# A change to a kernel

A Trainium2 kernel in raw Bass. Each change is traced through the code before it is run; then its result is given, and at the end why.

## The inputs

The reference program's inputs, by name, type and shape:

~~~text
x: float32 [6250, 128]
src: int32 [200000]
dst: int32 [200000]
edge_type_32: int32 [200000]
edge_weight: float32 [200000]
edge_weight1: float32 [200000, 1]
L0_gnn_W1: float32 [128, 256]
L0_gnn_b1: float32 [128]
L0_gnn_W2: float32 [128, 256]
L0_gnn_b2: float32 [128]
L1_gnn_weight: float32 [8, 128, 128]
L1_gnn_w_comp: float32 [32, 8]
L1_gnn_bias_param: float32 [128]
~~~

## The kernel

This version passes the check below. Parts that the changes do not touch are left out, as marked.

~~~python
import numpy as np
import concourse.bass as bass
from concourse import mybir
from contextlib import ExitStack
P = 128
N, E, D = 6250, 200000, 128
RELS, BASES = 32, 8
NBLK = -(-N // P)
NPAD = NBLK * P
NFULL = N // P
NREST = N - NFULL * P
HI = NPAD // P
# ... lines 13 to 52 left out
CHUNKS = []
for first, sizes, bank0 in PASSES:
    at = first
    for c, nb in enumerate(sizes):
        CHUNKS.append((at, nb, bank0 + c))
        at += nb
PASS_CHUNKS = [range(0, 4), range(4, 7), range(7, 10), range(10, 13)]
# ... lines 60 to 74 left out
UNIT = {u: n for n, u in enumerate(UNITS)}
UNIT_END = [max(n for n, u in enumerate(UNITS) if u[0] == step) + 1 for step in range(STEPS)]
# ... lines 77 to 87 left out
HALF, QUART = 8, 4
# ... lines 89 to 91 left out
def regular(nc, flag, x, src, dst, etype, w, w1, lin1, b1, lin2, b2, Wrel, wcomp, brel, out):
    with ExitStack() as ctx:
        def sb(name, shape, dt=F32):
            return ctx.enter_context(nc.sbuf_tensor(name, shape, dt))
        def sem(name):
            return nc.alloc_semaphore(name=name)
# ... lines 98 to 103 left out
        X = sb("X", [P, NBLK, D])
        XT = sb("XT", [P, NPAD])
        H1 = sb("H1", [P, NBLK, D])
# ... lines 107 to 110 left out
        ident = sb("ident", [P, P])
        ident_h = sb("ident_h", [P, P], F16)
        ones = sb("ones", [P, P])
        iota = sb("iota", [P, P])
        vwin = sb("vwin", [P, 3, WBLK])
        cnt = sb("cnt", [P, 4, WBLK])
        idx1 = sb("idx1", [P, WBLK], I32)
        idx2 = sb("idx2", [P, WBLK], I32)
        hc = sb("hc", [P, TBLK])
# ... lines 120 to 127 stand in the diff
        st = sb("st", [P, 2, 8, 4])
        bn = sb("bn", [P, 2, 4, 6])
        mv = sb("mv", [P, 2, 4, 2])
        arena = sb("arena", [P, 22912])
        def cut(at, n):
            return arena[:, at:at + n]
        h1_flat = H1[:].rearrange("p a b -> p (a b)")
# ... lines 135 to 156 left out
        NATS, NATE, NATN = (XT[:, j * TBLK * P:(j + 1) * TBLK * P].rearrange("p (k c) -> p k c", c=P) for j in range(3))
        wtmp = XT[:, 4992:5504].rearrange("p (j c) -> p j c", c=D)
# ... lines 159 to 161 left out
        NT = [cut(16256 + j * 512, 512) for j in range(2)]
        HR = [cut(17280 + j * 512, 512) for j in range(2)]
        HY = [cut(18304 + j * 512, 512) for j in range(2)]
        SQ = cut(19328, 512)
# ... lines 166 to 200 left out
        PS = ctx.enter_context(nc.psum_tensor("PS", [P, 8 * 512], F32))
        def bank(b, n=512, off=0):
            return PS[:, b * 512 + off:b * 512 + off + n]
# ... lines 204 to 210 left out
        s_small = sem("weights_loaded")
# ... lines 212 to 253 left out
        s_rs = sem("weight_sums_spread")
        s_rw = sem("weight_sums_inverted")
        s_ng = sem("neighbours_scaled")
        s_node = sem("nodes_multiplied")
# ... lines 258 to 264 stand in the diff
        s_y = sem("residual_added")
        s_var = sem("variances_made")
        s_std = sem("deviation_rooted")
        s_ln = sem("normalized")
# ... lines 269 to 299 left out
        s_sortcp = sem("sorted_copied")
        s_srow = sem("source_rows_spread")
        s_st2 = sem("sources_marked")
        s_gs = sem("sources_multiplied")
        s_gc = sem("sources_copied")
# ... lines 305 to 311 stand in the diff
            return bass.AP(t.tensor, first, [[P, P], [P * P, 12], [1, n]])
        def rows(t, b0, nb):
# ... lines 314 to 319 stand in the diff
        def _(sp):
            NATDi, NATD2i = NATD.bitcast(I32), NATD2.bitcast(I32)
            def natural(to, t, loaded):
                sp.dma_start(to[:, 0:12, :], blocks_of(t, 0, P)).then_inc(loaded, 16)
                sp.dma_start(to[0:TAIL, 12, :], tiles_of(t, 12 * P * P, TAIL, P)).then_inc(loaded, 16)
                sp.dma_start(to[TAIL:TAIL + 1, 12, 0:HALF_TILE], tiles_of(t, WHOLE * P, 1, HALF_TILE)).then_inc(loaded, 16)
# ... lines 326 to 340 left out
            sp.dma_start(NATD2i[:, 0:12, :], blocks_of(dst, P, P)).then_inc(s_nat2, 16)
            sp.dma_start(NATD2i[0:TAIL - 1, 12, :], tiles_of(dst, P + 12 * P * P, TAIL - 1, P)).then_inc(s_nat2, 16)
            sp.dma_start(NATD2i[TAIL - 1:TAIL, 12, 0:HALF_TILE], tiles_of(dst, WHOLE * P, 1, HALF_TILE)).then_inc(s_nat2, 16)
            natural(NATE.bitcast(I32), etype, s_nat)
# ... lines 345 to 357 stand in the diff
            sp.dma_start(X[0:NREST, NFULL, :], x[NFULL * P:N, :]).then_inc(s_x, 16)
            for n in range(NWIN // BATCH):
                sp.wait_ge(s_ev, (BATCH // GROUP) * (n + 1))
                sp.dma_start(A_d[n * BATCH:(n + 1) * BATCH].rearrange("w q c -> q w c"),
# ... lines 362 to 365 left out
            for l in range(2):
                for p, (at, sizes, bank0) in enumerate(PASSES):
# ... lines 368 to 374 left out
            for c, at, nb in normal_chunks():
                sp.wait_ge(s_ln, c + 1)
                sp.dma_start(rows(x1_d, at, nb), X[:, at:at + nb, :]).then_inc(s_x1, 16)
            for m, c in enumerate(OUT_ORDER):
                at, nb = OUT_CHUNKS[c]
                sp.wait_ge(s_ln, len(CHUNKS) + m + 1)
                if at + nb <= NFULL:
                    sp.dma_start(rows(out, at, nb), HY[m % 2][:, 0:nb * P].rearrange("p (b c) -> p b c", c=D)).then_inc(s_out[m % 2], 16)
                else:
                    sp.dma_start(out[NFULL * P:N, :], HY[m % 2][0:NREST, 0:D]).then_inc(s_out[m % 2], 16)
# ... lines 385 to 387 left out
        def _(pool):
# ... lines 389 to 395 left out
            nc.gpsimd.memset(ident[:], 1.0).then_inc(s_ident, 1)
# ... lines 397 to 399 left out
            nc.gpsimd.affine_select(out=ident[:], in_=ident[:], compare_op=ALU.is_equal, fill=0.0, base=0,
                                    pattern=[[1, P]], channel_multiplier=-1).then_inc(s_ident, 1)
            nc.gpsimd.memset(X[:, NFULL, :], 0.0).then_inc(s_pre, 1)
# ... lines 403 to 449 left out
            pool.wait_ge(s_x1, 16 * len(CHUNKS))
# ... lines 451 to 457 left out
        def _(act):
            act.wait_ge(s_heads, TBLK)
            for b in range(4):
                n = min(512, TBLK * P - b * 512)
                nc.scalar.activation(HEADS[:, b * 512:b * 512 + n], bank(b, n), ACT.Copy).then_inc(s_headc, 1)
            act.wait_ge(s_natw, 48)
            nc.scalar.activation(REC_of[:, 2, :], NATW.rearrange("p k c -> p (k c)"), ACT.Copy).then_inc(s_recw, 1)
            act.wait_ge(s_win, 1)
            act.wait_ge(s_headc, 4)
            for k in range(BY_SIGN, WBLK):
                if k > BY_SIGN:
                    act.wait_ge(s_sign, k - BY_SIGN)
                nc.scalar.activation(SIGNS[:, 0:WHOLE + 1], HEADS[:, 0:WHOLE + 1], ACT.Sign, bias=vwin[:, 1, k:k + 1],
                                     accum_out=cnt[:, 0, k:k + 1]).then_inc(s_sign, 1)
            act.wait_ge(s_nat, 16 * 6)
            act.wait_ge(s_rec, 2)
            for area in (NATS, NATE):
                nc.scalar.activation(area, area.bitcast(I32), ACT.Copy).then_inc(s_natf, 1)
            act.wait_ge(s_wt, 1)
            nc.scalar.activation(WT_sb[:].rearrange("p a b -> p (a b)"), bank(7), ACT.Copy).then_inc(s_wtc, 1)
            def copied(k):
                n = windows_in(k)
                act.wait_ge(s_kt, k + 1)
                for j, t in enumerate((K1T, K2T, WWT)):
                    nc.scalar.activation(t[:, k * P:k * P + n], bank(6 + k % 2, n, j * P), ACT.Copy).then_inc(s_ktc, 1)
            def tiles(k):
                n = min(P, TILES - k * P)
                act.wait_ge(s_nt, k + 1)
                for j, t in ((0, SRC), (2, ET), (3, NORM)):
                    nc.scalar.activation(t[:, k * P:k * P + n], bank(5, n, j * P), ACT.Copy).then_inc(s_ntc, 1)
            def weighted(n, q):
                if q == 0:
                    act.wait_ge(s_hot, n + 1)
                for i in (range(0, 4), range(4, BY_ACT))[q]:
                    v, r = n * BATCH + i, n % 2 * BATCH + i
                    nc.scalar.activation(S1[:, r, :], S1[:, r, :], ACT.Copy, scale=WWT[:, v:v + 1]).then_inc(s_wa, 1)
# ... lines 494 to 496 left out
            for k in range(WBLK):
                if k + 1 < WBLK:
                    copied(k + 1)
                for i in range(windows_in(k) // GROUP):
# ... lines 501 to 507 left out
                    nc.scalar.activation(ST[0:M1, n % 3, q * GROUP * P:(q + 1) * GROUP * P],
                                         PS[0:M1, q * GROUP * P:(q + 1) * GROUP * P], ACT.Copy).then_inc(s_ev, 1)
                    if i == 4 and k < TBLK:
                        tiles(k)
            def x_copied(c):
                n = min(4, NBLK - 4 * c) * P
                act.wait_ge(s_xt, c + 1)
                nc.scalar.activation(XT[:, c * 512:c * 512 + n], bank(7, n), ACT.Copy).then_inc(s_xtc, 1)
            for a, t in enumerate((SRC, LOC, ET, NORM)):
# ... lines 517 to 520 left out
                nc.scalar.activation(R4[:, :, a], t[:, 0:REGION], ACT.Copy).then_inc(s_r4, 1)
            for c in range(TBLK):
                x_copied(c)
            act.wait_ge(s_tot, 1)
            nc.scalar.activation(TOTALS[:, :, 0], bank(7, CLASSES, 256), ACT.Copy).then_inc(s_totc, 1)
# ... lines 526 to 559 stand in the diff
                if s >= 1:
                    act.wait_ge(s_coef, s)
                if s in GROUP_AT:
                    nc.scalar.activation(RELT2[0:PER * RELS, :], bank(7, P, P)[0:PER * RELS, :], ACT.Copy)
                nc.scalar.activation(RELT, bank(6), ACT.Copy).then_inc(s_relc, 1)
            nch = len(CHUNKS)
            def rectified(m):
                at, nb = OUT_CHUNKS[OUT_ORDER[m]]
                act.wait_ge(s_add, added(OUT_AT[m]))
                nc.scalar.activation(HR[m % 2][:, 0:nb * P], reprT[:, cols(at, nb)], ACT.Relu, bias=bcol[:, 1:2]).then_inc(s_act, 1)
            def rooted(m):
# ... lines 571 to 573 left out
                nc.scalar.activation(st[:, h, 3, 0:nb], mv[:, h, 0:nb, 1], ACT.Sqrt, bias=eps_ln[:, 0:1]).then_inc(s_std, 1)
            relations(0)
            for s in range(STEPS):
# ... lines 577 to 580 left out
                for u in units_in(s):
                    n, (step, kind, i) = UNIT[u], u
                    act.wait_ge(s_u, n + 1)
                    if kind == "tile":
                        nc.scalar.activation(UB[s % 2][:, :, 4 * i * SPAN:4 * (i + 1) * SPAN].rearrange("p b (t j) -> p t b j", j=SPAN),
                                             bank(n % 2, 4 * BASIS).rearrange("p (t b j) -> p t b j", b=BASES, j=SPAN), ACT.Copy).then_inc(s_uc, 1)
                    else:
                        first = RING * SPAN + i * WIDE
                        nc.scalar.activation(UB[s % 2][:, :, first:first + WIDE],
                                             bank(n % 2, WIDE_BASIS).rearrange("p (b j) -> p b j", j=WIDE), ACT.Copy).then_inc(s_uc, 1)
                    if i == 0 and kind == "tile" and s in GROUP_AT:
# ... lines 592 to 595 left out
                        nc.scalar.activation(G2[q % 2].rearrange("p t c -> p (t c)"), bank(2, PER * D), ACT.Copy).then_inc(s_gc, 1)
# ... lines 597 to 604 left out
        def _(pe):
            pe.wait_ge(s_const, 2)
            pe.wait_ge(s_ident, 2)
            for k in range(TBLK):
                pe.wait_ge(s_diag, k + 1)
                nc.tensor.matmul(bank(k // 4, P, k % 4 * P), ones[:], DIAG[:, k, :], start=True, stop=True).then_inc(s_heads, 1)
            pe.wait_ge(s_iota, 1)
            nc.tensor.matmul(bank(4, P), ident[:], iota[:], start=True, stop=True).then_inc(s_num, 1)
            pe.wait_ge(s_small, N_SMALL)
# ... lines 614 to 618 left out
            def keys_transposed(k):
# ... lines 620 to 622 left out
                for j, a in enumerate((KEY[:, k % 2, :], GR[:, k % 3, 1, :], GR[:, k % 3, 2, :])):
                    last = nc.tensor.transpose(bank(6 + k % 2, P, j * P), a, ident[:])
                last.then_inc(s_kt, 1)
            def tiles_transposed(k):
# ... lines 627 to 629 left out
                for j, t in enumerate((NATS[:, k, :], NATD[:, k, 0:P], NATE[:, k, :], NATN[:, k, :])):
                    last = nc.tensor.transpose(bank(5, P, j * P), t, ident[:])
# ... lines 632 to 656 left out
            def x_transposed(c):
# ... lines 658 to 663 left out
                for j in range(min(4, NBLK - 4 * c)):
                    last = nc.tensor.transpose(bank(7, P, j * P), X[:, 4 * c + j, :], ident[:])
                last.then_inc(s_xt, 1)
            def weight_sums(c):
                p = [p for p in range(4) if c in PASS_CHUNKS[p]][0]
                at, nb, b = CHUNKS[c]
                off = (at - PASSES[p][0]) * P
                pe.wait_ge(s_acc, (p + 1) * NBLK)
                if c == 0:
                    pe.wait_ge(s_xtc, TBLK)
                else:
                    pe.wait_ge(s_h1T, c)
# ... lines 676 to 692 stand in the diff
                pe.wait_ge(s_xtc, TBLK)
                for j in range(CLASSES):
                    nc.tensor.matmul(bank(7, 1, 256 + j), MEMB[:, j, 0:P], ones[:, 0:1], start=True, stop=True)
                    last = nc.tensor.matmul(bank(7, 1, 256 + CLASSES + j)[0:REGION - P, :], MEMB[:, j, P:REGION], ones[:, 0:1], start=True, stop=True)
# ... lines 697 to 705 left out
            def sorted_transposed():
                pe.wait_ge(s_locn, 1)
                pe.wait_ge(s_sorted, 16)
                few = ident[0:GROUPS, 0:GROUPS]
# ... lines 710 to 714 left out
                nc.tensor.matmul(bank(7, 1, 500), ones[:], bad[:, 8:9], start=True, stop=True).then_inc(s_sortt, 1)
            for l in range(2):
                for p, (at, sizes, bank0) in enumerate(PASSES):
                    before = (l, p - 1) if p else (l - 1, 3)
                    for k in range(NBLK):
                        n = (l * 4 + p) * NBLK + k
                        pe.wait_ge(s_ld[n % 4], 16 * (n // 4 + 1))
                        if k == 0 and l * 4 + p >= 2:
                            done = sum(len(PASS_CHUNKS[j % 4]) for j in range(l * 4 + p - 1))
# ... lines 724 to 730 stand in the diff
                            pe.wait_ge(s_rankc, (CLASSES + 1) // 2)
                        off = 0
                        for c, nb in enumerate(sizes):
                            last = nc.tensor.matmul(bank(bank0 + c, nb * P), (X, H1)[l][:, k, :], AB[n % 4][:, off:off + nb * P],
# ... lines 735 to 744 left out
                            sorted_transposed()
                        if before[0] >= 0:
                            todo = list(PASS_CHUNKS[before[1]])
                            if before[0] == 0 and k % 4 == 1 and k // 4 < len(todo):
# ... lines 749 to 756 stand in the diff
                    pe.wait_ge(s_relc, s)
                if s in GROUP_AT:
                    pe.wait_ge(s_c, 2 * s)
                    pe.wait_ge(s_c2, groups_to(s - 1))
# ... lines 761 to 773 left out
            def source_rows(q):
                if q:
                    pe.wait_ge(s_st2, q)
                else:
                    pe.wait_ge(s_sortcp, 4)
                pe.wait_ge(s_y, len(CHUNKS) + transposed[0])
                nc.tensor.matmul(bank(3, PER * P), ident[0:GROUPS, q:q + 1].to_broadcast([GROUPS, P]), SRCN, start=True, stop=True).then_inc(s_srow, 1)
            def sources(q):
# ... lines 782 to 784 left out
                for c in range(PER):
                    for j in range(CLASS_BLOCKS):
                        last = nc.tensor.matmul(bank(2, D, c * D), ST2[q % 2][:, c, j, :], X[:, q // GROUP_CLASS * CLASS_BLOCKS + j, :],
# ... lines 788 to 818 left out
            def result_transposed(m):
                at, nb = OUT_CHUNKS[OUT_ORDER[m]]
                pe.wait_ge(s_act, m + 1)
                pe.wait_ge(s_y, len(CHUNKS) + m)
                pe.wait_ge(s_st2, groups_to(STEPS if m >= len(OUT_ORDER) - 2 else OUT_AT[m] + 4))
                for j in range(nb):
                    last = nc.tensor.transpose(bank(3, P, j * P), HR[m % 2][:, j * P:(j + 1) * P], ident[:])
# ... lines 826 to 831 stand in the diff
                if s + 1 < STEPS:
                    relations(s + 1)
                if s:
                    times_bases(s - 1)
# ... lines 836 to 850 left out
        def _(dve):
            n_chain = [0]
            def link(ins):
                n_chain[0] += 1
                ins.then_inc(s_dve, 1)
                dve.wait_ge(s_dve, n_chain[0])
            nc.vector.memset(ones[:], 1.0).then_inc(s_const, 1)
# ... lines 858 to 861 left out
            for k in range(TBLK):
                nc.vector.tensor_scalar(DIAG[:, k, :], ident[:], hc[:, k:k + 1], None, ALU.mult).then_inc(s_diag, 1)
            nc.vector.tensor_copy(NATD, NATD.bitcast(I32)).then_inc(s_natf, 1)
            dve.wait_ge(s_iota, 2)
            link(nc.vector.tensor_scalar(vwin[:, 2, :], vwin[:, 0, :], float(HI), None, ALU.mult))
            nc.vector.tensor_scalar(vwin[:, 1, :], vwin[:, 0, :], -1.0, 0.5, ALU.mult, ALU.add).then_inc(s_win, 1)
# ... lines 868 to 870 left out
            nc.vector.scalar_tensor_tensor(REC_of[:, 0, :].rearrange("p (k c) -> p k c", c=P), NATD[:, :, 0:P], float(HI),
                                           HI_AT.bitcast(I32).rearrange("p (k c) -> p k c", c=P), ALU.mult, ALU.add).then_inc(s_rec, 1)
            nc.vector.scalar_tensor_tensor(REC_of[:, 1, :], HI_AT.bitcast(I32), -float(P),
                                           NATS.rearrange("p k c -> p (k c)").bitcast(I32), ALU.mult, ALU.add).then_inc(s_rec, 1)
            link(nc.vector.tensor_copy(ident_h[:], ident[:]))
            dve.wait_ge(s_headc, 4)
            def compared(g):
                for k in ROW_GROUPS[g]:
                    link(nc.vector.tensor_scalar(JUNK[:, 0:WHOLE + 1], HEADS[:, 0:WHOLE + 1], vwin[:, 0, k:k + 1], None, ALU.is_lt, ALU.add,
                                                 accum_out=cnt[:, 0, k:k + 1]))
# ... lines 881 to 888 left out
            def offsets_found(g):
                ks = slice(ROW_GROUPS[g][0], ROW_GROUPS[g][-1] + 1)
                dve.wait_ge(s_row[g], 16 * len(ROW_GROUPS[g]))
                for k in ROW_GROUPS[g]:
                    link(nc.vector.tensor_scalar(COUNTED, DG[k], vwin[:, 0, k:k + 1], None, ALU.is_lt, ALU.add,
                                                 accum_out=cnt[:, 2, k:k + 1]))
# ... lines 895 to 928 left out
            def batch(n):
# ... lines 930 to 938 left out
                nc.vector.tensor_tensor(S1[:, rest, :], S1[:, rest, :],
                                        each(WWT, n)[:, BY_ACT:, :].to_broadcast([P, BATCH - BY_ACT, M1]), ALU.mult).then_inc(s_s1, 1)
# ... lines 941 to 965 left out
            def scaled(l, c):
                at, nb, b = CHUNKS[c]
                n = nb * P
                if l == 0:
                    dve.wait_ge(s_rs, c + 1)
                    link(nc.vector.tensor_scalar(RWB[:, cols(at, nb)], bank(7, n), EPS_WSUM, None, ALU.max))
# ... lines 972 to 979 stand in the diff
                dve.wait_ge(s_r4, 4)
                dve.wait_ge(s_sortc, 8)
                link(nc.vector.tensor_tensor(GE, R4[:, :, 0].unsqueeze(1).to_broadcast([P, CLASSES + 1, REGION]),
# ... lines 983 to 985 left out
            def ranks():
                dve.wait_ge(s_memb, 1)
                dve.wait_ge(s_rank, 1)
                for j in range(0, CLASSES, 2):
                    n = min(2, CLASSES - j)
                    nc.vector.tensor_tensor(RANK[:, j:j + n, :], bank(4 + j // 2, n * REGION).rearrange("p (k t) -> p k t", k=n), MEMB[:, j:j + n, :], ALU.mult).then_inc(s_rankc, 1)
            def overfull():
                dve.wait_ge(s_rankc, (CLASSES + 1) // 2)
                link(nc.vector.tensor_scalar(GE[:, 0:CLASSES, :], RANK, float(CLASS_TILES * P), None, ALU.is_ge, ALU.add, accum_out=bad[:, 5:6]))
                link(nc.vector.tensor_reduce(POS, GE[:, 0:CLASSES, :].rearrange("p k t -> p t k"), AX, ALU.add))
                link(nc.vector.tensor_tensor(OVER[:, 0, :], POS, SPILL, ALU.mult))
                link(nc.vector.tensor_scalar(OVER[:, 1, :], POS, -1.0, 1.0, ALU.mult, ALU.add))
            def based():
                link(nc.vector.tensor_tensor(MEMB, MEMB, BASE_OF_CLASS.unsqueeze(2).to_broadcast([P, CLASSES, REGION]), ALU.mult))
            def placed():
                link(nc.vector.tensor_tensor(RANK, RANK, MEMB, ALU.add))
            def slots():
                link(nc.vector.tensor_reduce(POS, RANK.rearrange("p k t -> p t k"), AX, ALU.add))
                link(nc.vector.tensor_tensor(POS, POS, OVER[:, 1, :], ALU.mult))
                nc.vector.tensor_tensor(SLOT, POS, OVER[:, 0, :], ALU.add).then_inc(s_pos, 1)
            def wide_places():
# ... lines 1007 to 1012 left out
                link(nc.vector.tensor_scalar(junk, flat, float(WIDE), None, ALU.is_ge, ALU.add, accum_out=bad[0:GROUPS, 6:7]))
                link(nc.vector.tensor_scalar(junk, flat, FAR - N, None, ALU.is_ge, ALU.add, accum_out=bad[0:GROUPS, 7:8]))
# ... lines 1015 to 1022 left out
            def stats(h, at, nb, count, to=X):
                for j in range(nb):
                    link(nc.vector.bn_stats(bn[:, h, j, :], HY[h][:, j * P:(j + 1) * P]))
                for j in range(nb):
                    link(nc.vector.bn_aggr(mv[:, h, j, :], bn[:, h, j, :]))
                dve.sem_inc(s_var, 1)
                dve.wait_ge(s_std, count)
                link(nc.vector.reciprocal(st[:, h, 4, 0:nb], st[:, h, 3, 0:nb]))
                for j in range(nb):
                    made = X[:, at + j, :] if to is X else to[:, j * P:(j + 1) * P]
                    link(nc.vector.tensor_scalar(made, HY[h][:, j * P:(j + 1) * P], mv[:, h, j, 0:1], st[:, h, 4, j:j + 1], ALU.subtract, ALU.mult))
                dve.sem_inc(s_ln, 1)
            def finished(c):
                at, nb, b = CHUNKS[c]
                h = c % 2
                dve.wait_ge(s_nrm, c + 1)
# ... lines 1039 to 1045 stand in the diff
                width = sum(sizes) * P
                todo = list(PASS_CHUNKS[p - 1]) if p else []
                for k in range(NBLK):
                    n = p * NBLK + k
                    dve.wait_ge(s_ld[n % 4], 16 * (n // 4 + 1))
                    if k == 0:
                        if p >= 2:
                            dve.wait_ge(s_rs, PASS_CHUNKS[p - 2][-1] + 1)
# ... lines 1054 to 1057 left out
                    if k % 4 == 2 and k // 4 < len(todo):
                        scaled(0, todo[k // 4])
                    if (p, k) in sorting:
                        sorting[p, k]()
            for c in PASS_CHUNKS[3]:
                scaled(0, c)
            for p in range(4):
                for c in PASS_CHUNKS[p]:
                    scaled(1, c)
                for c in PASS_CHUNKS[p]:
# ... lines 1068 to 1082 left out
            def matrix(s):
# ... lines 1084 to 1086 left out
                nc.vector.tensor_tensor(PLACE, PLACE, spread(of_step(NORM, s), RING, SPAN), ALU.mult).then_inc(s_place, 1)
# ... lines 1088 to 1092 left out
                for q in range(2):
                    ks = slice(8 * q, 8 * q + 8)
                    nc.vector.tensor_tensor(C[s % 2][:, ks, :, :], coef[:, ks, :].unsqueeze(3).to_broadcast([P, 8, BASES, SPAN]),
                                            PLACE[:, ks, :].unsqueeze(2).to_broadcast([P, 8, BASES, SPAN]), ALU.mult).then_inc(s_c, 1)
            def wide_matrix(s):
# ... lines 1098 to 1105 left out
                nc.vector.tensor_tensor(C2[q % 2], coef.unsqueeze(3).to_broadcast([P, PER, BASES, WIDE]),
                                        PLACE2.unsqueeze(2).to_broadcast([P, PER, BASES, WIDE]), ALU.mult).then_inc(s_c2, 1)
# ... lines 1108 to 1134 left out
            dve.wait_ge(s_ln, len(CHUNKS))
            dve.wait_ge(s_node, 2 * len(CHUNKS))
# ... lines 1137 to 1140 left out
            def summed(m):
# ... lines 1142 to 1146 left out
                nc.vector.tensor_tensor(HY[h][:, 0:n], bank(3, n), X[:, at:at + nb, :].rearrange("p a b -> p (a b)"), ALU.add).then_inc(s_y, 1)
            def normalized(m):
                at, nb = OUT_CHUNKS[OUT_ORDER[m]]
                dve.wait_ge(s_y, len(CHUNKS) + m + 1)
# ... lines 1151 to 1205 left out
def general(nc, flag, x, src, dst, etype, w, w1, lin1, b1, lin2, b2, Wrel, wcomp, brel, out):
    with ExitStack() as ctx:
        def sb(name, shape, dt=F32):
            return ctx.enter_context(nc.sbuf_tensor("general_" + name, shape, dt))
        def sem(name):
            return ctx.enter_context(nc.semaphore("general_" + name))
# ... lines 1212 to 1218 left out
        S = [sb(f"S{s}", [P, SORTS[s].tiles, 4], I32) for s in range(2)]
        Sf = [t[:].bitcast(F32) for t in S]
        X = sb("X", [P, NBLK, D])
        H1 = sb("H1", [P, NBLK, D])
# ... lines 1223 to 1227 left out
        ident = sb("ident", [P, P])
# ... lines 1229 to 1231 left out
        ones = sb("ones", [P, P], F16)
# ... lines 1233 to 1256 left out
        SQUARES, NORM, SUM, NEG_MEAN, DEVIATION, STD, INV_NORM = range(7)
        WT_sb = sb("WT_sb", [P, 4, D])
        bias = sb("bias", [1, 2, D])
# ... lines 1260 to 1277 left out
        squares = stage(2, 1)
# ... lines 1279 to 1287 left out
        PS = ctx.enter_context(nc.psum_tensor("general_PS", [P, 8 * 512], F32))
        def bank(b, n=512, off=0):
            return PS[:, b * 512 + off:b * 512 + off + n]
# ... lines 1291 to 1303 left out
        s_small = sem("weights_loaded")
        s_rows = sem("rows_area_free")
        s_go = sem("pool_go")
        s_go_act = sem("scalar_go")
# ... lines 1308 to 1341 left out
        N_EDGES, N_NODES, N_SMALL = 16 * 12, 32, 16 * (5 + QUART + 1)
# ... lines 1343 to 1357 left out
        def _(sp):
            with irregular(sp):
# ... lines 1360 to 1369 left out
                sp.dma_start(X[:, 0:NFULL, :], rows(x, 0, NFULL)).then_inc(s_nodes, 16)
                sp.dma_start(X[0:NREST, NFULL, :], x[NFULL * P:N, :]).then_inc(s_nodes, 16)
                sp.dma_start(H1[:, 0:2, :], lin1.rearrange("o (h i) -> o h i", h=2)).then_inc(s_small, 16)
                sp.dma_start(H1[:, 2:4, :], lin2.rearrange("o (h i) -> o h i", h=2)).then_inc(s_small, 16)
                sp.dma_start(bias[:, 0, :], b1.rearrange("(a c) -> a c", a=1)).then_inc(s_small, 16)
                sp.dma_start(bias[:, 1, :], b2.rearrange("(a c) -> a c", a=1)).then_inc(s_small, 16)
                sp.dma_start(Wr[:], Wrel.rearrange("b i o -> i b o")).then_inc(s_small, 16)
                for k in range(QUART):
                    sp.dma_start(wcd[k * RELS:(k + 1) * RELS, k, :], wcomp).then_inc(s_small, 16)
                with nc.allow_non_contiguous_dma(reason="128 words, once"):
                    sp.dma_start(brel_c[:], brel.rearrange("(p a) -> p a", a=1)).then_inc(s_small, 16)
# ... lines 1381 to 1397 left out
                for i in range(NSEPT):
                    sp.wait_ge(lay[2]["stored"], (i + 1) * SEPT)
                    n = min(SEPT, NFULL - i * SEPT)
                    sp.dma_start(rows(out, i * SEPT, n), X[:, i * SEPT:i * SEPT + n, :]).then_inc(s_out, 16)
                sp.dma_start(out[NFULL * P:N, :], X[0:NREST, NFULL, :]).then_inc(s_out, 16)
                sp.wait_ge(s_out, 16 * (NSEPT + 1))
        @block.gpsimd
        def _(pool):
            with irregular(pool):
# ... lines 1407 to 1418 left out
                nc.gpsimd.memset(X[:, NFULL, :], 0.0).then_inc(s_preset, 1)
                nc.gpsimd.memset(wcd[:], 0.0).then_inc(s_preset, 1)
                nc.gpsimd.memset(stats[:], 0.0).then_inc(s_preset, 1)
                def scatter(s, last):
                    d = srt[s]
                    def step(i):
                        for h in range(2):
                            pool.wait_ge(d["rec"], i * 8 + h * 4 + 4)
                            pool.wait_ge(d["idx"], i * 2 + h + 1)
                            pool.sem_inc(s_go, 1)
# ... lines 1429 to 1438 left out
                for l, tab in enumerate((x, h1_d, x1_d)):
# ... lines 1440 to 1442 left out
                    def step(i):
                        for q in range(4):
# ... lines 1445 to 1447 left out
                            pool.sem_inc(s_go, 1)
# ... lines 1449 to 1461 left out
        def _(act):
            with irregular(act):
                words = (((raw[:, DST, :], locs[:, 0, :], rawf[:, WT, :], locs[:, 0, :]),
                          (raw[:, SRC, :], raw[:, DST, :], rawf[:, WT1, :], raw[:, ET, :])))
                def deviations(i, d, number):
                    act.wait_ge(d["for_root"], i + 1)
                    act.sem_inc(s_go_act, 1)
                    for j in range(SEPT):
                        nc.scalar.activation(squares[:, j * D:(j + 1) * D], node(H1, i, j), ACT.Square, bias=stats[:, NEG_MEAN, j:j + 1],
                                             accum_out=stats[:, DEVIATION, j:j + 1]).then_inc(d["squares"], 1)
                    act.wait_ge(d["squares"], number)
                    nc.scalar.activation(stats[:, STD, :], stats[:, DEVIATION, :], ACT.Sqrt, bias=eps_ln[:, 0:1], scale=1.0 / D).then_inc(d["root"], 1)
                def fill(s):
                    d = srt[s]
                    def step(i):
                        for h in range(2):
                            if due(i * (HALF * 16)):
                                act.wait_ge(d["scat"][h], i * (HALF * 16))
                            for wd, a in enumerate(words[s]):
                                to = (rringf if wd else rring)[:, h * HALF:(h + 1) * HALF, wd]
                                nc.scalar.activation(to, a[:, bass.ds(i * RING + h * HALF, HALF)], ACT.Copy).then_inc(d["rec"], 1)
# ... lines 1483 to 1492 left out
                nc.scalar.activation(WT_sb[:].rearrange("p a b -> p (a b)"), bank(7), ACT.Copy).then_inc(s_wtc, 1)
                for l in range(2):
# ... lines 1495 to 1501 left out
                    def step(i, own):
                        for q in range(4):
# ... lines 1504 to 1507 left out
                            nc.scalar.activation(idx[:, ks], S[0][:, frm, 0], ACT.Copy).then_inc(d["idx"][q], 1)
                            if due(i * QUART + T0[l]):
                                act.wait_ge(d["sel"][q], i * QUART + T0[l])
                            nc.scalar.activation(rringf[:, ks, 1:3], Sf[0][:, frm, 1:3], ACT.Copy).then_inc(d["rec"][q], 1)
                        if own:
                            if due(i):
                                act.wait_ge(d["ownT"], i)
                            nc.scalar.activation(own_st.rearrange("p (b c) -> p b c", c=D), (X, H1)[l][:, bass.ds(i * SEPT, SEPT), :], ACT.Copy).then_inc(d["ownst"], 1)
# ... lines 1516 to 1521 left out
                    def transposed(i):
# ... lines 1523 to 1525 left out
                        nc.scalar.activation(meanT, trs(), ACT.Copy).then_inc(d["trc"], 1)
                    def step(i, ahead):
# ... lines 1528 to 1531 left out
                        if l == 0:
                            nc.scalar.activation(Hi, Hi, ACT.Relu).then_inc(d["stored"], 1)
                        else:
                            nc.scalar.activation(Hi, Hi, ACT.Relu).then_inc(d["relu"], 1)
                            act.wait_ge(d["relu"], i + 1)
                            act.sem_inc(s_go_act, 1)
                            for j in range(SEPT):
                                nc.scalar.activation(squares[:, j * D:(j + 1) * D], node(H1, i, j), ACT.Square,
                                                     accum_out=stats[:, SQUARES, j:j + 1]).then_inc(d["squares"], 1)
                            act.wait_ge(d["squares"], i * (2 * SEPT) + SEPT)
# ... lines 1542 to 1551 left out
                def records(i):
                    nc.scalar.activation(rringf[:, :, 1:4], Sf[1][:, bass.ds(i * RING, RING), 1:4], ACT.Copy).then_inc(d["rec"][0], 1)
                def indices(i, q):
                    nc.scalar.activation(idx[:, q * QUART:(q + 1) * QUART], S[1][:, bass.ds(i * RING + q * QUART, QUART), 0], ACT.Copy).then_inc(d["idx"][q], 1)
                def relations(i):
                    act.wait_ge(d["relT"], i + 1)
                    nc.scalar.activation(relT.rearrange("p a b -> p (a b)"), bank(0), ACT.Copy).then_inc(d["relTc"], 1)
                def step(i, ahead):
# ... lines 1560 to 1562 left out
                    for q in range(4):
# ... lines 1564 to 1570 left out
                        for k in range(0, QUART, 2):
                            t = q * QUART + k
                            act.wait_ge(d["mm"][q], i * QUART + (T0[2] + k + 2))
                            nc.scalar.activation(Ub[:, :, t:t + 2, :].rearrange("p b t j -> p t b j"),
                                                 basis_sums(t, 2).rearrange("p (t b j) -> p t b j", t=2, j=DWIN), ACT.Copy).then_inc(d["uc"][q], 1)
# ... lines 1576 to 1582 left out
                def relu(i):
                    if due(i):
                        act.wait_ge(d["tr"], i)
                    nc.scalar.activation(relu2, reprT[:, bass.ds(i * (SEPT * P), SEPT * P)], ACT.Relu, bias=brel_c[:, 0:1]).then_inc(d["nst"], 1)
# ... lines 1587 to 1593 left out
        def _(pe):
            with irregular(pe):
# ... lines 1596 to 1599 left out
                def count(s, rhs, number):
                    pe.wait_ge(srt[s]["count_oh"], number)
                    nc.tensor.matmul(bank(s, SORTS[s].cells), ones[:], rhs[:, 0:SORTS[s].cells], start=False, stop=True, skip_group_check=True).then_inc(srt[s]["counted"], 1)
# ... lines 1603 to 1762 left out
                def link(ins):
                    n_chain[0] += 1
                    ins.then_inc(s_dve, 1)
                    dve.wait_ge(s_dve, n_chain[0])
# ... lines 1767 to 1982 left out
                                nc.vector.tensor_tensor(a, a, sums(t), ALU.add).then_inc(d["add"][q], 1)
# ... lines 1984 to 2064 left out
                        nc.vector.tensor_tensor(a, a, bank(6 + t // HALF, DWIN, t % HALF * DWIN), ALU.add).then_inc(d["add"][q], 1)
# ... lines 2066 to 2115 left out
~~~

## The check

Each version is built for the chip and then run in the instruction-level simulator with its race detector on. The run must end, and the outputs must be finite and agree with the reference within bounds. A version can fail by a data race, a semaphore race, a deadlock, NaN or inf, wrong values, a read of memory that it has not written, or a refusal by the build. The simulator fills memory that was never written with NaN and refuses most reads of bytes that still belong to an earlier tile.

## Change 1, to the kernel above

~~~diff
--- before.py
+++ after.py
@@ -120,8 +120,7 @@
         bad = sb("bad", [P, 9])
         ends = sb("ends", [P, len(OUT_CHUNKS) - 1])
         WT_sb = sb("WT_sb", [P, 4, D])
-        bias = sb("bias", [1, 2, D])
-        bcol = sb("bcol", [P, 2])
+        bcol = sb("bcol", [P, 3])
         Wr = sb("Wr", [P, BASES, D])
         wcd = sb("wcd", [P, 4, BASES])
         eps_ln = sb("eps_ln", [P, 1])
@@ -258,7 +257,6 @@
         s_hT = sem("nodes_multiplied_T")
         s_h1 = sem("hidden_made")
         s_h1T = sem("hidden_T_made")
-        s_go_act = sem("scalar_go")
         s_relu = sem("hidden_rectified")
         s_sq = sem("squares_summed")
         s_nrm = sem("norm_rooted")
@@ -305,7 +303,7 @@
         s_c2 = sem("wide_matrix_made")
         step_of = {q: at for at, q in GROUP_AT.items()}
         block = ctx.enter_context(nc.Block())
-        N_SMALL = 16 * 11
+        N_SMALL = 16 * 10
         def tiles_of(t, first, parts, n):
             return bass.AP(t.tensor, first, [[P, parts], [1, n]])
         def blocks_of(t, first, n):
@@ -314,6 +312,8 @@
             return t[b0 * P:(b0 + nb) * P, :].rearrange("(b p) c -> p b c", p=P)
         def cols(b0, nb):
             return slice(b0 * P, (b0 + nb) * P)
+        def turned_bank(c):
+            return 3 if c >= len(PASS_CHUNKS[0]) and c % 2 else 7
         def normal_chunks():
             return [(c, at, nb) for c, (at, nb, b) in enumerate(CHUNKS)]
         @block.sync
@@ -345,13 +345,12 @@
             natural(NATN, w1, s_nat)
             sp.dma_start(wtmp[:, 0:2, :], lin1.rearrange("o (h i) -> o h i", h=2)).then_inc(s_small, 16)
             sp.dma_start(wtmp[:, 2:4, :], lin2.rearrange("o (h i) -> o h i", h=2)).then_inc(s_small, 16)
-            sp.dma_start(bias[:, 0, :], b1.rearrange("(a c) -> a c", a=1)).then_inc(s_small, 16)
-            sp.dma_start(bias[:, 1, :], b2.rearrange("(a c) -> a c", a=1)).then_inc(s_small, 16)
             sp.dma_start(Wr[:], Wrel.rearrange("b i o -> i b o")).then_inc(s_small, 16)
             for k in range(4):
                 sp.dma_start(wcd[k * RELS:(k + 1) * RELS, k, :], wcomp).then_inc(s_small, 16)
-            with nc.allow_non_contiguous_dma(reason="256 words, once"):
+            with nc.allow_non_contiguous_dma(reason="384 words, once"):
                 sp.dma_start(bcol[:, 0:1], b1.rearrange("(p a) -> p a", a=1)).then_inc(s_small, 16)
+                sp.dma_start(bcol[:, 2:3], b2.rearrange("(p a) -> p a", a=1)).then_inc(s_small, 16)
                 sp.dma_start(bcol[:, 1:2], brel.rearrange("(p a) -> p a", a=1)).then_inc(s_small, 16)
             sp.wait_ge(s_pre, 8)
             sp.dma_start(X[:, 0:NFULL, :], rows(x, 0, NFULL)).then_inc(s_x, 16)
@@ -526,34 +525,46 @@
             nc.scalar.activation(TOTALS[0:REGION - P, :, 1], bank(7, CLASSES, 256 + CLASSES)[0:REGION - P, :], ACT.Copy).then_inc(s_totc, 1)
             for c, (at, nb, b) in enumerate(CHUNKS):
                 n = nb * P
+                act.wait_ge(s_hT, c + 1)
+                nc.scalar.activation(XT[:, cols(at, nb)], bank(7, n), ACT.Relu, bias=bcol[:, 0:1]).then_inc(s_h1T, 1)
                 act.wait_ge(s_node, c + 1)
                 if c == PASS_CHUNKS[1][0]:
                     act.wait_ge(s_pos, 1)
-                nc.scalar.activation(H1[:, at:at + nb, :].rearrange("p a b -> p (a b)"), bank(b, n), ACT.Relu).then_inc(s_h1, 1)
-                act.wait_ge(s_hT, c + 1)
-                nc.scalar.activation(XT[:, cols(at, nb)], bank(7, n), ACT.Relu, bias=bcol[:, 0:1]).then_inc(s_h1T, 1)
+                nc.scalar.activation(H1[:, at:at + nb, :].rearrange("p a b -> p (a b)"), bank(b, n), ACT.Copy).then_inc(s_h1, 1)
             def sorted_copied():
                 act.wait_ge(s_tab2, 1)
                 n = GROUPS * PER
                 nc.scalar.activation(SRCN.rearrange("p (c e) -> p c e", c=PER), SORTED_of[:, :, :, 0], ACT.Copy).then_inc(s_sortcp, 1)
                 for t, at in ((LOC2, bank(7, n)), (ET2, bank(7, n, n)), (NORM2, bank(3, n))):
                     nc.scalar.activation(t, at.rearrange("p (c q) -> p q c", c=PER), ACT.Copy).then_inc(s_sortcp, 1)
-            for c, (at, nb, b) in enumerate(CHUNKS):
-                n, h = nb * P, c % 2
+            def hidden(c):
+                n, h = CHUNKS[c][1] * P, c % 2
+                act.wait_ge(s_hT, len(CHUNKS) + c + 1)
+                if c >= 2:
+                    act.wait_ge(s_node, len(CHUNKS) + c - 1)
+                nc.scalar.activation(HR[h][:, 0:n], bank(turned_bank(c), n), ACT.Relu, bias=bcol[:, 2:3]).then_inc(s_relu, 1)
+            def squares(c):
+                at, nb, b = CHUNKS[c]
+                h = c % 2
                 act.wait_ge(s_node, len(CHUNKS) + c + 1)
-                if c >= 2:
-                    act.wait_ge(s_y, c - 1)
-                nc.scalar.activation(HR[h][:, 0:n], bank(b, n), ACT.Relu).then_inc(s_relu, 1)
-                act.wait_ge(s_relu, c + 1)
-                act.sem_inc(s_go_act, 1)
                 for j in range(nb):
-                    nc.scalar.activation(SQ[:, j * P:(j + 1) * P], HR[h][:, j * P:(j + 1) * P], ACT.Square,
-                                         accum_out=st[:, h, 0, j:j + 1]).then_inc(s_sq, 1)
+                    nc.scalar.activation(SQ[:, j * P:(j + 1) * P], bank(b, P, j * P), ACT.Square, accum_out=st[:, h, 0, j:j + 1]).then_inc(s_sq, 1)
                 act.wait_ge(s_sq, at + nb)
                 nc.scalar.activation(st[:, h, 1, 0:nb], st[:, h, 0, 0:nb], ACT.Sqrt).then_inc(s_nrm, 1)
+            def deviation(c):
+                nb, h = CHUNKS[c][1], c % 2
                 act.wait_ge(s_var, c + 1)
                 nc.scalar.activation(st[:, h, 3, 0:nb], mv[:, h, 0:nb, 1], ACT.Sqrt, bias=eps_ln[:, 0:1]).then_inc(s_std, 1)
-                if c == PASS_CHUNKS[0][-1]:
+            for p in range(4):
+                hidden(PASS_CHUNKS[p][0])
+                for c in PASS_CHUNKS[p]:
+                    if c + 1 in PASS_CHUNKS[p]:
+                        hidden(c + 1)
+                    squares(c)
+                    if c - 1 in PASS_CHUNKS[p]:
+                        deviation(c - 1)
+                deviation(PASS_CHUNKS[p][-1])
+                if p == 0:
                     sorted_copied()
             def relations(s):
                 act.wait_ge(s_relT, s + 1)
@@ -676,17 +687,27 @@
                 nc.tensor.matmul(bank(7, nb * P), ones[:], ACC[p % 2][:, off:off + nb * P], start=True, stop=True).then_inc(s_rs, 1)
             def linear(l, c):
                 at, nb, b = CHUNKS[c]
+                n = nb * P
                 pe.wait_ge(s_ng, l * len(CHUNKS) + c + 1)
+                to = 7
                 if l:
+                    to = turned_bank(c)
                     pe.wait_ge(s_h1T, len(CHUNKS))
+                    if c > len(PASS_CHUNKS[0]) + 1:
+                        pe.wait_ge(s_relu, c - 1)
+                    elif to == 7 and c:
+                        pe.wait_ge(s_relu, c)
+                nc.tensor.matmul(bank(to, n), WT_sb[:, 2 * l, :], XT[:, cols(at, nb)], start=True, stop=False)
+                nc.tensor.matmul(bank(to, n), WT_sb[:, 2 * l + 1, :], NT[c % 2][:, 0:n], start=False, stop=True).then_inc(s_hT, 1)
+            def turned(l, c):
+                at, nb, b = CHUNKS[c]
+                if l:
+                    pe.wait_ge(s_relu, c + 1)
+                else:
+                    pe.wait_ge(s_h1T, c + 1)
                 for j in range(nb):
-                    nc.tensor.matmul(bank(b, P, j * P), XT[:, cols(at + j, 1)], WT_sb[:, 2 * l, :], start=True, stop=False)
-                    nc.tensor.matmul(bank(b, P, j * P), NT[c % 2][:, j * P:(j + 1) * P], WT_sb[:, 2 * l + 1, :], start=False, stop=False)
-                    last = nc.tensor.matmul(bank(b, P, j * P), ones[0:1, :], bias[:, l, :], start=False, stop=True)
+                    last = nc.tensor.transpose(bank(b, P, j * P), HR[c % 2][:, j * P:(j + 1) * P] if l else XT[:, cols(at + j, 1)], ident[:])
                 last.then_inc(s_node, 1)
-                if l == 0:
-                    nc.tensor.matmul(bank(7, nb * P), WT_sb[:, 0, :], XT[:, cols(at, nb)], start=True, stop=False)
-                    nc.tensor.matmul(bank(7, nb * P), WT_sb[:, 1, :], NT[c % 2][:, 0:nb * P], start=False, stop=True).then_inc(s_hT, 1)
             def members_ranked():
                 pe.wait_ge(s_memb, 1)
                 pe.wait_ge(s_sortc, 8)
@@ -724,7 +745,7 @@
                             if done <= len(CHUNKS):
                                 pe.wait_ge(s_h1, done)
                             else:
-                                pe.wait_ge(s_relu, done - len(CHUNKS))
+                                pe.wait_ge(s_y, done - len(CHUNKS))
                         if l and p == 0:
                             pe.wait_ge(s_h1, CHUNK_OF[k] + 1)
                         if l == 0 and p == 1 and k == 0:
@@ -749,8 +770,14 @@
                                 weight_sums(todo[k // 4])
                             if k % 4 == 0 and 1 <= k // 4 <= len(todo):
                                 linear(before[0], todo[k // 4 - 1])
-            for c in PASS_CHUNKS[3]:
-                linear(1, c)
+                            if k % 4 == 3 and 1 <= k // 4 <= len(todo):
+                                turned(before[0], todo[k // 4 - 1])
+            final = list(PASS_CHUNKS[3])
+            linear(1, final[0])
+            for c in final:
+                if c + 1 in final:
+                    linear(1, c + 1)
+                turned(1, c)
             def relations(s):
                 pe.wait_ge(s_rel, s + 1)
                 if s:
@@ -826,6 +853,7 @@
                 last.then_inc(s_ft, 1)
                 transposed[0] += 1
             pe.wait_ge(s_relu, len(CHUNKS))
+            pe.wait_ge(s_y, len(CHUNKS))
             relations(0)
             coefficients(0)
             for s in range(STEPS):
@@ -972,8 +1000,7 @@
                     link(nc.vector.reciprocal(RWB[:, cols(at, nb)], RWB[:, cols(at, nb)]))
                 m = l * len(CHUNKS) + c
                 if m >= 2:
-                    dve.wait_ge(s_node, m - 1)
-                    dve.wait_ge(s_hT, min(m - 1, len(CHUNKS)))
+                    dve.wait_ge(s_hT, m - 1)
                 dve.wait_ge(s_dmm, (l * 4 + [p for p in range(4) if c in PASS_CHUNKS[p]][0] + 1) * NBLK)
                 nc.vector.tensor_tensor(NT[c % 2][:, 0:n], bank(b, n), RWB[:, cols(at, nb)], ALU.mult).then_inc(s_ng, 1)
             def classes():
@@ -1039,7 +1066,7 @@
                 link(nc.vector.tensor_scalar(st[:, h, 2, 0:nb], st[:, h, 1, 0:nb], EPS_NORM, None, ALU.max))
                 link(nc.vector.reciprocal(st[:, h, 2, 0:nb], st[:, h, 2, 0:nb]))
                 for j in range(nb):
-                    link(nc.vector.scalar_tensor_tensor(HY[h][:, j * P:(j + 1) * P], HR[h][:, j * P:(j + 1) * P], st[:, h, 2, j:j + 1], X[:, at + j, :], ALU.mult, ALU.add))
+                    link(nc.vector.scalar_tensor_tensor(HY[h][:, j * P:(j + 1) * P], bank(b, P, j * P), st[:, h, 2, j:j + 1], X[:, at + j, :], ALU.mult, ALU.add))
                 dve.sem_inc(s_y, 1)
                 stats(h, at, nb, c + 1)
             for p, (at, sizes, bank0) in enumerate(PASSES):
~~~

### Trace

**Step 1. The diff, hunk by hunk.**
- SBUF: `bias` goes; `bcol` grows to 3 columns.
- `s_go_act` goes; N_SMALL becomes 160.
- `turned_bank(c)` is 3 for odd c >= 4, else 7.
- SP: two row-bias DMAs go; one column DMA for b2 is added.
- ACT, layer 0: Relu from bank 7 into XT first, then Copy from bank b into H1.
- ACT, layer 1: split into `hidden` (turned bank to HR), `squares` (bank b) and `deviation`, interleaved.
- PE: `linear` makes only the transposed product; `turned` transposes it into bank b and increments `s_node`.
- PE, pass start: `s_y` replaces `s_relu`. `turned` is called at k % 4 == 3, and the tail is interleaved.
- PE, before relations: an `s_y` wait is added.
- DVE: `scaled` drops its `s_node` wait and keeps the one on `s_hT`. `finished` reads bank b instead of HR.

**Step 2. Small loads.** Are there 10? lin1, lin2, Wr, four wcd and three bcol make 10, times 16 = 160, equal to `N_SMALL = 16 * 10`. Column 2 is written by the b2 DMA under `s_small`. `hidden` reads it after `s_hT`, which follows PE's `pe.wait_ge(s_small, N_SMALL)`.

**Step 3. Arithmetic.** Is the result the same? The old node product was XT block^T @ W plus bias, then relu. The new one is W^T @ XT, plus bias per partition (the feature), relu, then a transpose against `ident`. The feature dimension lies on partitions, so `bias=bcol[:, 2:3]` is right. Layer 0's H1 copy needs no relu, since XT was already rectified. `squares` and `finished` read rectified values from bank b. The values agree.

**Step 4. Layer 0 order.** Chunk 0 is handled in pass 1: weight_sums at k=1, linear at k=4, turned at k=7, weight_sums(1) at k=5.
- Bank 7: weight_sums(1) waits `s_h1T >= 1`, so ACT's read of chunk 0 is over. linear(0,c) waits `s_ng`, after DVE's link has read the sums.
- XT: ACT overwrites its columns after `s_hT >= c+1`, when both matmuls are done. turned waits `s_h1T >= c+1`.
- Bank b: the aggregate was read by the DVE before `s_ng`, which PE waited for in linear.
- Could the `s_pos` wait at c=4 form a cycle? The h1T of chunk 4 now comes before it, so PE is released earlier than before.
- Last, c=12: turned at k=15 of (1,0). `s_h1 >= CHUNK_OF[k]+1` asks for 11 only at blocks near k=40. Closed.

**Step 5. Layer 1, bank reuse.** At (1,2), k=0, done = 13+4 = 17, so PE waits `s_y >= 4`. At (1,3) done = 20 gives `s_y >= 7`. The last reader of bank b is the DVE in finished(c), and `dve.sem_inc(s_y, 1)` follows linked instructions, so it signals completion.

Turned banks:
- c=0: 7, where the prior reader is covered by `s_h1T >= 13`.
- c=1,2,3: wait `s_relu >= c`.
- c=4: `s_relu >= 4`.
- c=5: bank 3 with no relu wait. Its earlier reader finished(3) is covered by `s_y >= 4` at k=0.
- c=6: `s_relu >= 5`, prior user 4. c=7: `s_relu >= 6`, prior user 5. c=12: `s_relu >= 11`, prior user 10.

**Step 6. HR, NT and st rings.** hidden(2) waits `s_node >= 14`, which is turned(1,0), now HR's only reader. scaled with m=15 waits `s_hT >= 14`, so linear(1,0) is done with NT[0]. squares(c) overwrites st of c-2 after deviation(c-2), which waited `s_var >= c-1`. The DVE had then passed its reads of st rows 1 and 2. deviation(c) overwrites row 3 after `s_var >= c+1`, past the reciprocal of c-2. Each of these holds.

**Step 7. Collisions of ACT and DVE.** finished(c) reads bank b after `s_nrm >= c+1`, which follows squares(c). Meanwhile ACT may read the turned bank or bank b of c+1. Bank 3 is an aggregate bank only for c=3, and hidden(4) reads bank 7. The visible uses of banks 4 to 6 for RANK, gated at pass 1, fit pass 1 on 4–6. PASSES itself is left out.

**Step 8. A cycle?** finished(0) needs deviation(0), which ACT issues after hidden(2) and squares(1). squares(1) needs turned(1,1) at k=11. Its linear needs `s_ng >= 15`, and the DVE issues all scaled of the pass before any finished. linear(1,3) wants `s_relu >= 3`: hidden(2) needs linear(1,2) and turned(1,0) only. Tail: linear 10, linear 11, turned 10, linear 12, turned 11, turned 12. linear(1,11) waits `s_relu >= 10`, linear(1,12) `s_relu >= 11`; hidden(10) opens the pass on ACT. scaled(1,12) waits `s_hT >= 24`, which is linear(1,10). No cycle.

**Step 9. Sorted tiles in banks 7 and 3.** `sorted_copied` reads both on ACT after deviation(3) and before hidden(4). Can linear(1,4), at k=4 of (1,2), overwrite bank 7 first? It waits `s_relu >= 4`, which precedes sorted_copied on ACT, and `s_ng >= 18`, from the DVE's scaled(1,4). That closes only if the DVE has waited for the copies before pass 1's scaled; the DVE lines following finished are left out, as is the call point of sorted_transposed. This stays open. Bank 3 is safer: linear(1,5) at k=8 follows turned(1,4) at k=7, which waits `s_relu >= 5`, so hidden(4), queued behind sorted_copied. The Trainium skill's PSUM page says that two engines on the same bank and quadrant at once raise a collision, so an unordered overlap would count.

**Step 10. Would sorted_transposed placed late deadlock?** At k > 7 of (1,2), turned(1,4) would wait on hidden(4), behind sorted_copied and its tables. At k=0 to 3 there is none, and `s_y >= 4` also clears bank 3 for it. The placement is left out.

**Step 11. Operand rules.** `scalar_tensor_tensor` has one tensor in PSUM and X in SBUF. The Trainium skill's PSUM page allows a single PSUM tensor input for VectorE. ACT reads PSUM in `squares`. Transposes are fp32 of at most 128 columns per slice, within one bank. The matmul width is n <= 512, one bank.

**Step 12. Hand-over to the relations.** PE waits `s_relu >= 13` and `s_y >= 13` before banks 0 to 7 are reused, which covers ACT's hidden reads and the DVE's finished reads. The DVE waits `s_node >= 26` before the last phase, and linear's XT reads precede that on PE.

**Step 13. Weighing.** The printed chains close. The riskiest new access is linear(1,4) writing bank 7 next to ACT's copies of the sorted tiles, with `pe.wait_ge(s_ng, ...)` the only printed line that could close it, through unseen DVE order. A race there is the main alternative. No printed line proves a fault, so the forecast is a pass with moderate confidence.

Verdict before the run: it passes the check (chance of passing: 62 in 100).

### Result

The version failed with a data race.

~~~text
PsumBankConflict: PSUM bank conflict (core 0): PE WRITE(PS) and the earlier Activation READ(PS) both use PSUM bank 7, partitions 0-31, and nothing orders them: the earlier instruction is Activation instruction #2561 and engine PE is only synchronized with Activation instructions through #2558.
Prior Instruction I-10455 : ACT Activation out=[dt.float32@arena_set+22490:[[22912, 128], [1, 210]]] in=[dt.float32@PS_set+3794:[[4096, 128], [1, 70], [70, 3]], 0, 1, 0] func=ActivationFunctionType.Copy  update:S[sorted_copied]++1
Current Instruction I-18734 :  PE Matmult wait:S[hidden_rectified]>=4 out=[dt.float32@PS_set+3584:[[4096, 128], [1, 512]]] in=[dt.float32@XT_set+1664:[[6272, 128], [1, 512]], dt.float32@WT_sb_set+256:[[512, 128], [1, 128]]] start_tensor_calc=True stop_tensor_calc=False tile_size=(128, 128) tile_position=(0, 0) 
~~~

## Trying a fix

Step 9 found this race. Offset 3794 is bank 7, column 210: the `ET2` copy in `sorted_copied`, instruction #2561. The `s_relu` wait for 4 is `linear(1,4)`'s, and PE is synchronized only through #2558. PE must wait for all four `s_sortcp` increments, which also orders bank 3.

~~~diff
--- before.py
+++ after.py
@@ -694,4 +694,6 @@
                     to = turned_bank(c)
                     pe.wait_ge(s_h1T, len(CHUNKS))
+                    if c == len(PASS_CHUNKS[0]):
+                        pe.wait_ge(s_sortcp, 4)
                     if c > len(PASS_CHUNKS[0]) + 1:
                         pe.wait_ge(s_relu, c - 1)
~~~

The wait puts `linear(1,4)` after ACT's bank 7 copies and, by PE order, `linear(1,5)` after the bank 3 copy. The message lists the `ET2` read as earlier, so it did not depend on this matmul, and the `NORM2` copy has no further wait; a deadlock is unlikely. The total of `s_sortcp` stays 4. The remaining risk is a DVE read of the sorted banks in left-out lines, or a later hazard hidden so far. Chance of passing: 82 in 100.

The patched version passed the check.

The pass confirms that waiting for all four `s_sortcp` increments closes the reported race, and that no deadlock or later hazard shows in this run; the patched version was not run on a chip. The patch cures the fault and keeps the change. It gives up one overlap: `linear(1,4)` also waits for the `NORM2` copy from bank 3. The try says that PE must wait for all four increments, but three are enough for the reported race: they come from the `SRCN`, `LOC2` and `ET2` copies, in ACT's order, and the fourth comes after the three that such a wait counts. Bank 3 was already ordered: `turned(1,4)` comes before `linear(1,5)` on PE and waits for `s_relu >= 5`, which `hidden(4)` gives, behind `sorted_copied` on ACT.

## Why change 1 failed

Different engines that use one PSUM bank and quadrant must be ordered; the rule comes from the message and the Trainium skill's PSUM page. Before the change layer 1's `linear` wrote only `bank(b, ...)`, and its bank 7 matmuls stood under `if l == 0`. The page says that the chip raises `PSUM_COLLISION` and that colliding readers mostly get wrong data; an early matmul would also replace unread tile data. A chip can be harmed (not run).

The trace in hindsight. Step 9 found the exact place, then left it: "This stays open." It allowed that unseen DVE lines might wait for the copies. The printed code leaned the other way: `sorted_copied()` comes after `deviation(PASS_CHUNKS[p][-1])`, `s_relu >= 4` is met before it, and the only printed wait on `s_sortcp` is in `source_rows`, much later. The new bank 7 write thus had no printed closing wait, and step 13 still turned that into a pass with "No printed line proves a fault".

Step 5 listed `s_relu >= 4` for chunk 4 as if `hidden` were bank 7's only prior reader, and left out the sorted copies. Step 13 named `s_ng` as the line that could close it; the message shows that it does not reach the copies.

To carry over. When a matmul output moves to a PSUM bank that another phase also uses, list every access that another engine makes to that bank in the same quadrants, side jobs like `sorted_copied` included, and require that each is ordered before or after the matmul. Where the access must come first, the matmul needs a wait, direct or through a chain, that is met only once that access has completed: by its own increment or by one ordered after it. A wait that an earlier instruction on the same engine can meet does not order it.
